# A change to a kernel

A Trainium2 kernel in raw Bass. Each change is traced through the code before it is run; then its result is given, and at the end why.

## The inputs

The reference program's inputs, by name, type and shape:

~~~text
x: float32 [3125, 128]
src: int32 [50000]
dst: int32 [50000]
edge_type_16: int32 [50000]
L0_gnn_eps: float32 [1]
L0_gnn_W1: float32 [128, 128]
L0_gnn_b1: float32 [128]
L0_gnn_W2: float32 [128, 128]
L0_gnn_b2: float32 [128]
L1_gnn_bases: float32 [8, 128, 128]
L1_gnn_coefficients: float32 [16, 8]
L1_gnn_w_self: float32 [128, 128]
~~~

## The kernel

This version passes the check below. Parts that the changes do not touch are left out, as marked.

~~~python
import numpy as np
import concourse.bass as bass
from concourse import mybir
from contextlib import ExitStack
F32 = mybir.dt.float32
F16 = mybir.dt.float16
BF16 = mybir.dt.bfloat16
I32 = mybir.dt.int32
ALU = mybir.AluOpType
ACT = mybir.ActivationFunctionType
AX = mybir.AxisListType
N_NODES, N_EDGES, D, N_REL, N_BASES = 3125, 50000, 128, 16, 8
P = 128
TILES = 25
NP = N_NODES // TILES
DIV_MUL, DIV_SHIFT = 5243, 17
EC = 400
EP = N_EDGES // EC
GROUPS = 4
SORTS = [(0, 0, 155, 11), (0, 155, 245, 11), (1, 0, 400, 13)]
COLS = [cols for _, _, cols, _ in SORTS]
GROUP = [group for _, _, _, group in SORTS]
RING = [GROUPS * group for group in GROUP]
MOST = [(EP * cols + TILES * (P - 1)) // P for cols in COLS]
ROUNDS = [-(-most // ring) for most, ring in zip(MOST, RING)]
CHUNKS = [rounds * ring for rounds, ring in zip(ROUNDS, RING)]
CHUNKS_BEFORE = [sum(CHUNKS[:s]) for s in range(3)]
COLS_BEFORE = [sum(COLS[:s]) for s in range(3)]
# ... lines 29 to 44 stand in the diff
        def sb(name, shape, dt):
            return ctx.enter_context(nc.sbuf_tensor(name, shape, dt))
        def sem(name):
            return ctx.enter_context(nc.semaphore(name))
        h_table = nc.dram_tensor("h_table", [N_NODES, D], F32).ap()
        z_table = nc.dram_tensor("z_table", [N_NODES * N_REL, D], F32).ap()
        iota_i = sb("iota_i", [P, BANK], I32)
# ... lines 52 to 57 stand in the diff
        ones = sb("ones", [P, P], F32)
        zeros_h = sb("zeros_h", [P, P], F16)
        w1_sb = sb("w1_sb", [D, D], F32)
        w2_sb = sb("w2_sb", [D, D], F32)
# ... lines 62 to 68 stand in the diff
        w_rel = sb("w_rel", [D, N_REL, D], F32)
        ends_i = [sb("dst_i", [EP, EC], I32), sb("src_i", [EP, EC], I32)]
        dst_i, src_i = ends_i
        type_i = sb("type_i", [EP, EC], I32)
        t0 = sb("t0", [EP, EC], I32)
        t1 = sb("t1", [EP, EC], I32)
        low_i = sb("low_i", [EP, EC], I32)
        tile_h = sb("tile_h", [EP, EC], F16)
        row_i = sb("row_i", [EP, EC], I32)
        member_flat = sb("member", [EP, TILES * EC], BF16)
# ... lines 79 to 86 stand in the diff
        adjust = sb("adjust", [EP, TILES], F32)
        need_i = sb("need_i", [P, TILES], I32)
        need_f = sb("need_f", [P, TILES], F32)
        upto = sb("upto", [P, TILES], F32)
# ... lines 91 to 99 stand in the diff
        pad_f = sb("pad_f", [P, WIDEST], F32)
        row_of = [sb(f"row_of{s}", [P, CHUNKS[s]], I32) for s in range(3)]
        key_of = [sb(f"key_of{s}", [P, CHUNKS[s]], F32) for s in range(3)]
        row_stage = sb("row_stage", [P, GROUPS, max(GROUP)], I32)
        gathered = sb("gathered", [P, max(RING), D], F32)
        node_hot = sb("node_hot", [P, max(HOTS), NP], F32)
        x_sb = sb("x_sb", [NP, TILES, D], F32)
        h_sb = sb("h_sb", [NP, TILES, D], F32)
        stats = sb("stats", [NP, TILES, 6], F32)
        mv = sb("mv", [NP, TILES, 2], F32)
# ... lines 110 to 119 stand in the diff
        USED = (TILES - BT * LASTB) * D
        pre_ps = ps[0:EP, 7, 448:448 + TILES]
        tot_ps = ps[:, 7, 480:480 + TILES]
        room = BANK - USED
        sort_regions = []
        for w in CHUNKS:
            parts = [(0, 0, w, ps[:, 7, 0:w]), (1, 0, min(w, room), ps[:, LASTB, USED:USED + min(w, room)])]
# ... lines 127 to 129 left out
        ld_edge, ld_x, ld_w, ld_c = sem("ld_edge"), sem("ld_x"), sem("ld_w"), sem("ld_c")
# ... lines 131 to 133 left out
        a = sem("a")
        count_ready = sem("count_ready")
        prefix_done = sem("prefix_done")
# ... lines 137 to 145 stand in the diff
        got = [[sem(f"got{l}_{g}") for g in range(GROUPS)] for l in range(3)]
        nhot_ready = sem("nhot_ready")
        nhot_used = sem("nhot_used")
        var_ready = sem("var_ready")
        sd_ready = sem("sd_ready")
        norm_ready = sem("norm_ready")
        h_ready = sem("h_ready")
        h_stored = sem("h_stored")
        rst_ready = sem("rst_ready")
        featT_ps = sem("featT_ps")
        featT_ready = sem("featT_ready")
        hid_ps = sem("hid_ps")
        hid_ready = sem("hid_ready")
        y_ps = sem("y_ps")
        y_used = sem("y_used")
        h2T_ps = sem("h2T_ps")
        h2T_ready = sem("h2T_ready")
        wsT_ps = sem("wsT_ps")
        wsT_ready = sem("wsT_ready")
        wrel_ready = sem("wrel_ready")
        z_ps = sem("z_ps")
        z_even, z_odd = sem("z_even"), sem("z_odd")
        z_stored = [sem(f"z_stored{s}") for s in range(4)]
# ... lines 169 to 172 left out
        x_rows = x.rearrange("(p t) d -> p t d", t=TILES)
        h_rows = h_table.rearrange("(p t) d -> p t d", t=TILES)
        z_rows = z_table.rearrange("(p t r) d -> p t (r d)", t=TILES, r=N_REL)
# ... lines 176 to 181 stand in the diff
            with nc.sync.Fori(0, ROUNDS[s]) as r:
                for g in range(GROUPS):
                    sp.wait_ge(nhot_used, r * RING[s] + (CHUNKS_BEFORE[s] + (g + 1) * GROUP[s] + RING[0] - RING[s]))
                    sp.dma_start(row_stage[:, g, 0:GROUP[s]],
                                 row_of[s][:, bass.ds(r * RING[s] + g * GROUP[s], GROUP[s])]).then_inc(staged[s][g], 16)
        @block.sync
        def _(sp):
            for t, d in ((dst_i, dst), (src_i, src), (type_i, etype)):
                sp.dma_start(t[:, :], d.rearrange("(p c) -> p c", c=EC)).then_inc(ld_edge, 16)
            for p0, p1 in PARTS:
                sp.dma_start(x_sb[p0:p1, :, :], x_rows[p0:p1, :, :]).then_inc(ld_x, 16)
            sp.dma_start(w1_sb[:, :], W1).then_inc(ld_w, 16)
# ... lines 194 to 200 stand in the diff
            sp.wait_ge(h_ready, 1)
            for p0, p1 in PARTS:
                sp.dma_start(h_rows[p0:p1, :, :], h_sb[p0:p1, :, :]).then_inc(h_stored, 16)
            stage_rows(sp, 0)
            stage_rows(sp, 1)
            for t in range(TILES):
                for half in range(2):
                    slot = (2 * t + half) % 4
                    if half == 0:
                        sp.wait_ge(z_even, t + 1)
                    else:
                        sp.wait_ge(z_odd, t + 1)
                    for p0, p1 in PARTS:
                        sp.dma_start(z_rows[p0:p1, t, half * 1024:(half + 1) * 1024],
                                     z_stage[p0:p1, slot, :]).then_inc(z_stored[slot], 16)
            stage_rows(sp, 2)
            for g in range(NBANK):
                sp.wait_ge(out_ready, g + 1)
                a0, a1 = groups[g]
                for p0, p1 in PARTS:
                    sp.dma_start(out_rows[p0:p1, a0:a1, :], x_sb[p0:p1, a0:a1, :]).then_inc(out_stored, 16)
            sp.wait_ge(out_stored, 32 * NBANK)
        @block.gpsimd
# ... lines 224 to 229 stand in the diff
                    for q in range(3):
                        pool.wait_ge(z_stored[q], 32 * ((2 * TILES - q + 3) // 4))
                with nc.gpsimd.Fori(0, ROUNDS[s]) as r:
                    for g in range(GROUPS):
                        if s < 2:
                            pool.wait_ge(h_stored, 32)
                        else:
                            pool.wait_ge(z_stored[3], 32 * ((2 * TILES - 3 + 3) // 4))
                        pool.wait_ge(staged[s][g], r * 16 + 16)
                        pool.sem_inc(begun, 1)
                        for i in range(GROUP[s]):
                            pool.indirect_dma_start(
                                gathered[:, g * GROUP[s] + i, :], None, table,
                                bass.IndirectOffsetOnAxis(ap=row_stage[:, g, i:i + 1], axis=0)).then_inc(got[s][g], 16)
        @block.scalar
        def _(act):
            done = 0
            def own(ins):
                nonlocal done
                ins.then_inc(a, 1)
                done += 1
                act.wait_ge(a, done)
            act.wait_ge(consts_done, 1)
            act.wait_ge(var_ready, 1)
# ... lines 254 to 290 stand in the diff
            def own(ins):
                nonlocal done
                ins.then_inc(v, 1)
                done += 1
                dve.wait_ge(v, done)
            V = nc.vector
            dve.wait_ge(iota_done, 2)
            V.tensor_copy(iota_f[:, :], iota_i[:, :])
            V.tensor_copy(iota_h[:, :], iota_i[:, :])
# ... lines 300 to 325 stand in the diff
                cs = slice(c0, c0 + cols)
                key = ends_i[l][:, cs]
                row = (src_i if l == 0 else row_i)[:, cs]
                low, scr0, scr1, spot = low_i[:, cs], t0[:, cs], t1[:, cs], pos_i[:, cs]
                member_f = member_flat[:, 0:TILES * cols]
                running_f = spare[0:EP, 0:TILES * cols]
# ... lines 332 to 337 stand in the diff
                own(V.scalar_tensor_tensor(tile_h[:, cs], low, -float(TILES), key, ALU.mult, ALU.add))
                for b in range(TILES):
                    last = V.tensor_scalar(member[:, b, :], tile_h[:, cs], float(b), None, ALU.is_equal)
                own(last)
                own(V.tensor_tensor_scan(running_f, member_f, member_f, 0.0, ALU.add, ALU.bypass))
# ... lines 343 to 355 left out
                V.tensor_scalar(tile_of[:, :], tile_of[:, :], float(TILES - 1), float(D), ALU.min, ALU.mult).then_inc(tileof_ready, 1)
# ... lines 357 to 359 left out
                own(V.tensor_tensor(adjust[:, :], adjust[:, :], running[:, :, cols - 1], ALU.subtract))
                for b in range(TILES):
                    last = V.scalar_tensor_tensor(running[:, b, :], running[:, b, :], adjust[:, b:b + 1], member[:, b, :],
                                                  ALU.add, ALU.mult)
                own(last)
                own(V.tensor_reduce(chunk_f[l][:, cs], running.rearrange("p b c -> p c b"), AX.X, ALU.add))
                own(V.tensor_copy(spot, chunk_f[l][:, cs]))
# ... lines 367 to 373 stand in the diff
                V.tensor_scalar(scr0, row, 255, 4, ALU.bitwise_and, ALU.logical_shift_left)
                own(V.tensor_scalar(scr1, low, 15, None, ALU.bitwise_and))
                own(V.scalar_tensor_tensor(code_b[l][:, cs], scr0, -2048.0, scr1, ALU.add, ALU.add))
# ... lines 377 to 396 stand in the diff
                V.tensor_scalar(pad_f[:, 0:w], pa, 0.0, BIG, ALU.is_equal, ALU.mult)
                for k, c0, c1, where in sort_regions[s]:
                    if k == 1:
                        last = V.tensor_scalar(s1[:, c0:c1], where, 2048.0, None, ALU.add)
                own(last)
                V.memset(ps[:, LASTB, USED:BANK], 0.0)
                own(V.tensor_scalar(s2[:, 0:w], s0[:, 0:w], 3, 8, ALU.logical_shift_right, ALU.logical_shift_left))
                own(V.tensor_scalar(row_of[s][:, :], s1[:, 0:w], 4, None, ALU.logical_shift_right))
                V.tensor_tensor(row_of[s][:, :], row_of[s][:, :], s2[:, 0:w], ALU.add).then_inc(decoded, 1)
                dve.wait_ge(decoded, s + 1)
                own(V.tensor_scalar(s0[:, 0:w], s0[:, 0:w], 7, 4, ALU.bitwise_and, ALU.logical_shift_left))
# ... lines 408 to 449 stand in the diff
            own(V.tensor_scalar(eps1[:, :], eps1[:, :], 1.0, None, ALU.add))
            dve.wait_ge(nhot_used, RING[0] + CHUNKS_BEFORE[2])
            for g, (a0, a1) in enumerate(groups):
# ... lines 453 to 480 stand in the diff
                                psf[0:NP, a0 * D:a1 * D].rearrange("p (t d) -> p t d", d=D), ALU.add).then_inc(out_ready, 1)
        @block.tensor
# ... lines 483 to 489 stand in the diff
            def rank_sums(l):
                pe.wait_ge(count_ready, l + 1)
                T.matmul(pre_ps, before[0:EP, 0:EP], count[:, :], start=True, stop=True)
                T.matmul(tot_ps, ones[0:EP, :], count[:, :], start=True, stop=True).then_inc(prefix_done, 1)
                pe.wait_ge(tileof_ready, l + 1)
                for q in range(-(-CHUNKS[l] // P)):
                    w = min(P, CHUNKS[l] - q * P)
# ... lines 497 to 594 stand in the diff
                for t in range(a0, a1):
                    last = T.matmul(ps[0:NP, g, (t - a0) * D:(t - a0 + 1) * D], h2T[:, t * NP:(t + 1) * NP], wsT[:, :],
                                    start=True, stop=True)
                last.then_inc(self_ps, 1)
# ... lines 599 to 605 stand in the diff
    import concourse.bacc as _bacc
    from concourse.bass_utils import run_bass_kernel_spmd as _run
# ... lines 608 to 617 left out
~~~

## The check

Each version is built for the chip and then run in the instruction-level simulator with its race detector on. The run must end, and the outputs must be finite and agree with the reference within bounds. A version can fail by a data race, a semaphore race, a deadlock, NaN or inf, wrong values, a read of memory that it has not written, or a refusal by the build. The simulator fills memory that was never written with NaN and refuses most reads of bytes that still belong to an earlier tile.

## Change 1, to the kernel above

~~~diff
--- before.py
+++ after.py
@@ -29,16 +29,22 @@
 WIDEST = max(CHUNKS)
 HOTS = [2 * group for group in GROUP]
 GROW = 16
-SORT_BUFS = 5
-SORT_PER_ROUND = [0] + [COLS[s] // ROUNDS[s - 1] // SORT_BUFS * SORT_BUFS for s in (1, 2)]
-SORT_AHEAD = [COLS[0]] + [COLS[s] - ROUNDS[s - 1] * SORT_PER_ROUND[s] for s in (1, 2)]
-SORT_IN_GROUP = [[n * (g + 1) // GROUPS - n * g // GROUPS for g in range(GROUPS)] for n in SORT_PER_ROUND]
+BATCH = 5
+RUN = BATCH + 1
+BATCH_BUFS = 2
+BESIDE_ROUNDS = [0, 4, 5]
+BATCHES_IN_GROUP = [0] + [COLS[s] // (BATCH * GROUPS * BESIDE_ROUNDS[s]) for s in (1, 2)]
+PER_ROUND = [n * GROUPS for n in BATCHES_IN_GROUP]
+AHEAD = [COLS[s] // BATCH - BESIDE_ROUNDS[s] * PER_ROUND[s] for s in range(3)]
+BATCHES_BEFORE = [c // BATCH for c in COLS_BEFORE]
+assert all(n % BATCH_BUFS == 0 for n in PER_ROUND) and all(c % BATCH == 0 for c in COLS)
 BIG = 1000.0
 BANK = 512
 BT = BANK // D
 NBANK = -(-TILES // BT)
 SPLIT = 112
 EPS = 1e-5
+Z_LAG = 6
 def build(nc, x, src, dst, etype, eps, W1, b1, W2, b2, bases, coef, w_self, out):
     ctx = ExitStack()
     with ctx:
@@ -52,6 +58,7 @@
         pidx_i = sb("pidx_i", [P, 4], I32)
         iota_f = sb("iota_f", [P, BANK], F32)
         iota_h = sb("iota_h", [P, BANK], F16)
+        iota_run = sb("iota_run", [P, P, RUN], F16)
         pidx = sb("pidx", [P, 4], F32)
         ident = sb("ident", [P, P], F32)
         before = sb("before", [P, P], F32)
@@ -62,7 +69,7 @@
         ws_sb = sb("ws_sb", [D, D], F32)
         wsT = sb("wsT", [D, D], F32)
         b1_sb = sb("b1_sb", [D, 1], F32)
-        b2_sb = sb("b2_sb", [1, D], F32)
+        b2_sb = sb("b2_sb", [NP, 1, D], F32)
         eps1 = sb("eps1", [P, 1], F32)
         coef_sb = sb("coef_sb", [P, N_REL * N_BASES], F32)
         bases_sb = sb("bases_sb", [D, N_BASES, D], F32)
@@ -79,8 +86,8 @@
         spare = sb("spare", [P, TILES * EC], F32)
         pos_i = sb("pos_i", [EP, EC], I32)
         chunk_f = [sb(f"chunk_f{l}", [EP, EC], F32) for l in range(2)]
-        place_f = [sb(f"place_f{l}", [EP, EC], F32) for l in range(2)]
-        code_a = [sb(f"code_a{l}", [EP, EC], F32) for l in range(2)]
+        place_h = [sb(f"place_h{l}", [EP, EC + RUN - BATCH], F16) for l in range(2)]
+        code_a = [sb(f"code_a{l}", [EP, EC + RUN - BATCH], F16) for l in range(2)]
         code_b = [sb(f"code_b{l}", [EP, EC], F32) for l in range(2)]
         count = sb("count", [EP, TILES], F32)
         lower = sb("lower", [EP, TILES], F32)
@@ -91,9 +98,10 @@
         le_scr = sb("le_scr", [P, TILES], F32)
         tile_of = sb("tile_of", [P, 4], F32)
         tile_off = [sb(f"tile_off{s}", [1, ROUNDS[s] * GROUPS, GROW], I32) for s in range(3)]
-        chunk_hot = sb("chunk_hot", [EP, SORT_BUFS, WIDEST], F16)
-        place_hot = sb("place_hot", [EP, SORT_BUFS, P], F16)
-        place_val = sb("place_val", [EP, SORT_BUFS, 2, P], F16)
+        chunk_hot = sb("chunk_hot", [EP, BATCH_BUFS, BATCH, WIDEST], F16)
+        place_hot = sb("place_hot", [EP, BATCH_BUFS, P, RUN], F16)
+        place_val_a = sb("place_val_a", [EP, BATCH_BUFS, P, RUN], F16)
+        place_val_b = sb("place_val_b", [EP, BATCH_BUFS, BATCH, P], F16)
         s0 = sb("s0", [P, WIDEST], I32)
         s1 = sb("s1", [P, WIDEST], I32)
         s2 = sb("s2", [P, WIDEST], I32)
@@ -110,10 +118,12 @@
         sd = sb("sd", [NP, TILES], F32)
         rstd = sb("rstd", [NP, TILES], F32)
         epsc = sb("epsc", [P, 1], F32)
+        w_part = spare[:, 7400:7400 + N_REL * D].rearrange("p (r d) -> p r d", d=D)
         z_stage = spare[0:NP, 0:4 * 1024].rearrange("p (s n) -> p s n", s=4)
         h2T = spare[:, 4096:4096 + TILES * NP]
-        featT = spare[:, 7400:8400].rearrange("p (s n) -> p s n", s=2)
-        hidT = spare[:, 8400:9400].rearrange("p (s n) -> p s n", s=2)
+        featT = spare[:, 7400:7900]
+        hidT = spare[:, 7900:8400]
+        y_sum = spare[0:NP, 8400:8400 + BT * D].rearrange("p (t d) -> p t d", d=D)
         ps = ctx.enter_context(nc.psum_tensor("ps", [P, 8, BANK], F32))
         psf = ps[:, :, :].rearrange("p b c -> p (b c)")
         LASTB = NBANK - 1
@@ -137,9 +147,10 @@
         tileof_ready = sem("tileof_ready")
         tilerow_done = sem("tilerow_done")
         toff_ready = sem("toff_ready")
-        hot_ready = sem("hot_ready")
+        place_ready = sem("place_ready")
+        chunk_ready = sem("chunk_ready")
         val_ready = sem("val_ready")
-        hot_used = sem("hot_used")
+        batch_used = sem("batch_used")
         decoded = sem("decoded")
         staged = [[sem(f"staged{l}_{g}") for g in range(GROUPS)] for l in range(3)]
         begun = sem("begun")
@@ -176,6 +187,30 @@
         out_rows = out.rearrange("(p t) d -> p t d", t=TILES)
         PARTS = ((0, SPLIT), (SPLIT, NP))
         groups = [(BT * g, min(TILES, BT * (g + 1))) for g in range(NBANK)]
+        def z_half(n):
+            return psf[0:NP, (4 + 2 * (n % 2)) * BANK:(6 + 2 * (n % 2)) * BANK]
+        def batches_ahead(engine, s, sort_batch):
+            buf = BATCHES_BEFORE[s]
+            turns = AHEAD[s] // BATCH_BUFS
+            if turns:
+                with engine.Fori(0, turns) as r:
+                    for b in range(BATCH_BUFS):
+                        sort_batch(s, r * BATCH_BUFS + b, (buf + b) % BATCH_BUFS)
+            for b in range(turns * BATCH_BUFS, AHEAD[s]):
+                sort_batch(s, b, (buf + b) % BATCH_BUFS)
+        def rounds(engine, s, group_work, sort_batch):
+            beside = BESIDE_ROUNDS[s + 1] if s < 2 else 0
+            if beside:
+                with engine.Fori(0, beside) as r:
+                    for g in range(GROUPS):
+                        group_work(s, g, r)
+                        for b in range(g * BATCHES_IN_GROUP[s + 1], (g + 1) * BATCHES_IN_GROUP[s + 1]):
+                            sort_batch(s + 1, r * PER_ROUND[s + 1] + (AHEAD[s + 1] + b),
+                                       (BATCHES_BEFORE[s + 1] + AHEAD[s + 1] + b) % BATCH_BUFS)
+            if beside < ROUNDS[s]:
+                with engine.Fori(beside, ROUNDS[s]) as r:
+                    for g in range(GROUPS):
+                        group_work(s, g, r)
         block = ctx.enter_context(nc.Block())
         def stage_rows(sp, s):
             sp.wait_ge(decoded, s + 1)
@@ -194,7 +229,7 @@
             sp.dma_start(w2_sb[:, :], W2).then_inc(ld_w, 16)
             sp.dma_start(ws_sb[:, :], w_self).then_inc(ld_w, 16)
             sp.dma_start(b1_sb[:, :], b1.rearrange("(p o) -> p o", o=1)).then_inc(ld_w, 16)
-            sp.dma_start(b2_sb[:, :], b2.rearrange("(o d) -> o d", o=1)).then_inc(ld_w, 16)
+            sp.dma_start(b2_sb[:, 0, :], b2.rearrange("(o d) -> o d", o=1).to_broadcast([NP, D])).then_inc(ld_w, 16)
             sp.dma_start(eps1[:, :], eps.rearrange("(o d) -> o d", o=1).to_broadcast([P, 1])).then_inc(ld_w, 16)
             sp.dma_start(coef_sb[:, :], coef.rearrange("(o r) b -> o (r b)", o=1).to_broadcast([P, N_REL * N_BASES])).then_inc(ld_c, 16)
             sp.dma_start(bases_sb[:, :, :], bases.rearrange("b i o -> i b o")).then_inc(ld_c, 16)
@@ -224,6 +259,15 @@
         def _(pool):
             pool.iota(iota_i[:, :], [[1, BANK]], base=0, channel_multiplier=0).then_inc(iota_done, 1)
             pool.iota(pidx_i[:, :], [[P, 4]], base=0, channel_multiplier=1).then_inc(iota_done, 1)
+            pool.wait_ge(ld_c, 32)
+            for b in range(N_BASES):
+                base = bases_sb[:, b:b + 1, :].to_broadcast([D, N_REL, D])
+                share = coef_sb[:, :].rearrange("p (r b) -> p r b", b=N_BASES)[:, :, b:b + 1].to_broadcast([D, N_REL, D])
+                pool.tensor_tensor((w_part if b else w_rel)[:, :, :], base, share, ALU.mult).then_inc(wrel_ready, 1)
+                if b:
+                    pool.wait_ge(wrel_ready, 2 * b)
+                    pool.tensor_tensor(w_rel[:, :, :], w_rel[:, :, :], w_part[:, :, :], ALU.add).then_inc(wrel_ready, 1)
+                    pool.wait_ge(wrel_ready, 2 * b + 1)
             for s in range(3):
                 table = h_table if s < 2 else z_table
                 if s == 2:
@@ -254,37 +298,52 @@
             nc.scalar.activation(sd[:, :], mv[:, :, 1], ACT.Sqrt, bias=epsc[0:NP, :]).then_inc(sd_ready, 1)
             act.wait_ge(norm_ready, 1)
             nc.scalar.activation(h_sb[:, :, :], h_sb[:, :, :], ACT.Relu).then_inc(h_ready, 1)
-            def sort_column(s, col, n, b):
-                act.wait_ge(hot_ready, n)
-                l = SORTS[s][0]
-                for k, code in enumerate((code_a, code_b)):
-                    last = nc.scalar.activation(place_val[:, b, k, :], place_hot[:, b, :], ACT.Copy,
-                                                scale=code[l][:, bass.ds(col, 1)])
-                last.then_inc(val_ready, 1)
-            for s in range(3):
-                c0 = SORTS[s][1]
-                with nc.scalar.Fori(0, COLS[s] // SORT_BUFS) as r:
-                    for b in range(SORT_BUFS):
-                        sort_column(s, r * SORT_BUFS + (c0 + b), r * SORT_BUFS + (COLS_BEFORE[s] + b + 1), b)
-            for g, (a0, a1) in enumerate(groups):
-                w = (a1 - a0) * NP
-                act.wait_ge(featT_ps, g + 1)
-                nc.scalar.copy(featT[:, g % 2, 0:w], ps[:, g % 2, 0:w]).then_inc(featT_ready, 1)
-                act.wait_ge(hid_ps, g + 1)
-                nc.scalar.activation(hidT[:, g % 2, 0:w], ps[:, 2 + g % 2, 0:w], ACT.Relu, bias=b1_sb[:, :]).then_inc(hid_ready, 1)
-            act.wait_ge(var_ready, 2)
-            nc.scalar.activation(sd[:, :], mv[:, :, 1], ACT.Sqrt, bias=epsc[0:NP, :]).then_inc(sd_ready, 1)
-            act.wait_ge(norm_ready, 2)
-            nc.scalar.activation(h_sb[:, :, :], h_sb[:, :, :], ACT.Relu).then_inc(h_ready, 1)
-            for g, (a0, a1) in enumerate(groups):
-                act.wait_ge(h2T_ps, g + 1)
-                nc.scalar.copy(h2T[:, a0 * NP:a1 * NP], ps[:, g % 2, 0:(a1 - a0) * NP]).then_inc(h2T_ready, 1)
-            for t in range(TILES):
-                n = 2 * t + 1
-                act.wait_ge(z_ps, n + 1)
-                if n >= 4:
-                    act.wait_ge(z_stored[n % 4], 32 * (n // 4))
-                nc.scalar.copy(z_stage[:, n % 4, :], psf[0:NP, (n % 4) * 1024:(n % 4 + 1) * 1024]).then_inc(z_odd, 1)
+            def sort_batch(s, batch, buf):
+                l, c0, _, _ = SORTS[s]
+                act.wait_ge(place_ready, batch + (BATCHES_BEFORE[s] + 1))
+                for i in range(BATCH):
+                    nc.scalar.activation(place_val_b[:, buf, i, :], place_hot[:, buf, :, i], ACT.Copy,
+                                         scale=code_b[l][:, bass.ds(batch * BATCH + (c0 + i), 1)]).then_inc(val_ready, 1)
+            batches_ahead(nc.scalar, 0, sort_batch)
+            for s in (1, 2):
+                batches_ahead(nc.scalar, s, sort_batch)
+                with nc.scalar.Fori(0, BESIDE_ROUNDS[s]) as r:
+                    for b in range(PER_ROUND[s]):
+                        sort_batch(s, r * PER_ROUND[s] + (AHEAD[s] + b), (BATCHES_BEFORE[s] + AHEAD[s] + b) % BATCH_BUFS)
+            for step in range(NBANK + Z_LAG):
+                g = step
+                if 0 <= g < NBANK:
+                    act.wait_ge(featT_ps, g + 1)
+                    w = (groups[g][1] - groups[g][0]) * NP
+                    nc.scalar.copy(featT[:, 0:w], ps[:, g % 2, 0:w]).then_inc(featT_ready, 1)
+                g = step - 1
+                if 0 <= g < NBANK:
+                    act.wait_ge(hid_ps, g + 1)
+                    w = (groups[g][1] - groups[g][0]) * NP
+                    nc.scalar.activation(hidT[:, 0:w], ps[:, 2, 0:w], ACT.Relu, bias=b1_sb[:, :]).then_inc(hid_ready, 1)
+                g = step - 3
+                if 0 <= g < NBANK:
+                    a0, a1 = groups[g]
+                    act.wait_ge(var_ready, g + 2)
+                    nc.scalar.activation(sd[:, a0:a1], mv[:, a0:a1, 1], ACT.Sqrt, bias=epsc[0:NP, :]).then_inc(sd_ready, 1)
+                g = step - 4
+                if 0 <= g < NBANK:
+                    a0, a1 = groups[g]
+                    act.wait_ge(norm_ready, g + 2)
+                    nc.scalar.activation(h_sb[:, a0:a1, :], h_sb[:, a0:a1, :], ACT.Relu).then_inc(h_ready, 1)
+                g = step - 5
+                if 0 <= g < NBANK:
+                    a0, a1 = groups[g]
+                    act.wait_ge(h2T_ps, g + 1)
+                    nc.scalar.copy(h2T[:, a0 * NP:a1 * NP], ps[:, g % 2, 0:(a1 - a0) * NP]).then_inc(h2T_ready, 1)
+                g = step - Z_LAG
+                if 0 <= g < NBANK:
+                    for t in range(*groups[g]):
+                        n = 2 * t + 1
+                        act.wait_ge(z_ps, n + 1)
+                        if n >= 4:
+                            act.wait_ge(z_stored[n % 4], 32 * (n // 4))
+                        nc.scalar.copy(z_stage[:, n % 4, :], z_half(n)).then_inc(z_odd, 1)
         @block.vector
         def _(dve):
             done = 0
@@ -300,26 +359,31 @@
             V.memset(ones[:, :], 1.0)
             V.memset(zeros_h[:, :], 0.0)
             V.memset(epsc[:, :], EPS)
+            for l in range(2):
+                V.memset(place_h[l][:, :], 0.0)
+                V.memset(code_a[l][:, :], 0.0)
+            V.tensor_copy(iota_run[:, :, :],
+                          iota_i[:, 0:P].rearrange("p (v o) -> p v o", o=1).to_broadcast([P, P, RUN]))
             own(V.tensor_copy(pidx[:, :], pidx_i[:, :]))
             V.tensor_scalar(ident[:, :], iota_f[:, 0:P], pidx[:, 0:1], None, ALU.is_equal)
             V.tensor_scalar(before[:, :], iota_f[:, 0:P], pidx[:, 0:1], None, ALU.is_gt).then_inc(consts_done, 1)
-            def layer_norm(stage):
-                own(V.bn_aggr(mv[:, 0, :], stats[:, 0, :]))
-                for t in range(1, TILES):
-                    last = V.bn_aggr(mv[:, t, :], stats[:, t, :])
-                last.then_inc(var_ready, 1)
-                dve.wait_ge(var_ready, stage + 1)
-                dve.wait_ge(sd_ready, stage + 1)
-                own(V.reciprocal(rstd[:, :], sd[:, :]))
-                for t in range(TILES):
+            def norm(n, a0, a1):
+                dve.wait_ge(sd_ready, n + 1)
+                own(V.reciprocal(rstd[:, a0:a1], sd[:, a0:a1]))
+                for t in range(a0, a1):
                     last = V.tensor_scalar(h_sb[:, t, :], x_sb[:, t, :], mv[:, t, 0:1], rstd[:, t:t + 1],
                                            ALU.subtract, ALU.mult)
                 last.then_inc(norm_ready, 1)
+            def mean_var(a0, a1):
+                for t in range(a0, a1):
+                    last = V.bn_stats(stats[:, t, :], x_sb[:, t, :])
+                own(last)
+                for t in range(a0, a1):
+                    last = V.bn_aggr(mv[:, t, :], stats[:, t, :])
+                last.then_inc(var_ready, 1)
             dve.wait_ge(ld_x, 32)
-            for t in range(TILES):
-                last = V.bn_stats(stats[:, t, :], x_sb[:, t, :])
-            own(last)
-            layer_norm(0)
+            mean_var(0, TILES)
+            norm(0, 0, TILES)
             dve.wait_ge(ld_edge, 48)
             def rank(s):
                 l, c0, cols, _ = SORTS[s]
@@ -332,6 +396,7 @@
                 member = member_f.rearrange("p (b c) -> p b c", c=cols)
                 running = running_f.rearrange("p (b c) -> p b c", c=cols)
                 if l == 1:
+                    dve.wait_ge(wrel_ready, 2 * N_BASES - 1)
                     own(V.scalar_tensor_tensor(row, dst_i[:, cs], float(N_REL), type_i[:, cs], ALU.mult, ALU.add))
                 own(V.tensor_scalar(scr0, key, float(DIV_MUL), None, ALU.mult))
                 own(V.tensor_scalar(low, scr0, DIV_SHIFT, None, ALU.logical_shift_right))
@@ -367,7 +432,7 @@
                 V.tensor_scalar(scr0, spot, 7, None, ALU.logical_shift_right)
                 own(V.tensor_scalar(scr1, spot, P - 1, None, ALU.bitwise_and))
                 V.tensor_copy(chunk_f[l][:, cs], scr0)
-                own(V.tensor_copy(place_f[l][:, cs], scr1))
+                own(V.tensor_copy(place_h[l][:, cs], scr1))
                 V.tensor_scalar(scr0, row, 8, 3, ALU.logical_shift_right, ALU.logical_shift_left)
                 own(V.tensor_scalar(scr1, low, 4, None, ALU.logical_shift_right))
                 own(V.scalar_tensor_tensor(code_a[l][:, cs], scr0, 1.0, scr1, ALU.add, ALU.add))
@@ -377,20 +442,23 @@
                 dve.wait_ge(tilerow_done, s + 1)
                 V.tensor_copy(tile_off[s][:, :, 0:GROUP[s]],
                               ps[0:1, 7, 0:CHUNKS[s]].rearrange("p (g i) -> p g i", i=GROUP[s])).then_inc(toff_ready, 1)
-            def sort_column(s, col, n, b):
-                l = SORTS[s][0]
-                dve.wait_ge(hot_used, n)
-                V.tensor_scalar(chunk_hot[:, b, 0:CHUNKS[s]], iota_h[0:EP, 0:CHUNKS[s]], chunk_f[l][:, bass.ds(col, 1)],
-                                None, ALU.is_equal)
-                V.tensor_scalar(place_hot[:, b, :], iota_h[0:EP, 0:P], place_f[l][:, bass.ds(col, 1)],
-                                None, ALU.is_equal).then_inc(hot_ready, 1)
-            def sort_ahead(s):
-                c0 = SORTS[s][1]
-                with nc.vector.Fori(0, SORT_AHEAD[s] // SORT_BUFS) as r:
-                    for b in range(SORT_BUFS):
-                        sort_column(s, r * SORT_BUFS + (c0 + b), r * SORT_BUFS + (COLS_BEFORE[s] + b + 1), b)
+            def sort_batch(s, batch, buf):
+                l, c0, _, _ = SORTS[s]
+                dve.wait_ge(batch_used, batch + (BATCHES_BEFORE[s] + 1))
+                run = bass.ds(batch * BATCH + c0, RUN)
+                V.tensor_tensor(place_hot[:, buf, :, :], iota_run[0:EP, :, :],
+                                place_h[l][:, run].rearrange("p (o c) -> p o c", o=1).to_broadcast([EP, P, RUN]),
+                                ALU.is_equal).then_inc(place_ready, 1)
+                dve.wait_ge(place_ready, batch + (BATCHES_BEFORE[s] + 1))
+                V.tensor_tensor(place_val_a[:, buf, :, :], place_hot[:, buf, :, :],
+                                code_a[l][:, run].rearrange("p (o c) -> p o c", o=1).to_broadcast([EP, P, RUN]),
+                                ALU.mult)
+                for i in range(BATCH):
+                    V.tensor_scalar(chunk_hot[:, buf, i, 0:CHUNKS[s]], iota_h[0:EP, 0:CHUNKS[s]],
+                                    chunk_f[l][:, bass.ds(batch * BATCH + (c0 + i), 1)],
+                                    None, ALU.is_equal).then_inc(chunk_ready, 1)
             def decode(s):
-                dve.wait_ge(hot_used, SORT_BUFS + COLS_BEFORE[s] + COLS[s])
+                dve.wait_ge(batch_used, BATCH_BUFS + BATCHES_BEFORE[s] + COLS[s] // BATCH)
                 w = CHUNKS[s]
                 pa = ps[:, 7, 0:w]
                 own(V.tensor_scalar(s0[:, 0:w], pa, -1.0, 0.0, ALU.add, ALU.max))
@@ -408,42 +476,20 @@
                 own(V.tensor_scalar(s1[:, 0:w], s1[:, 0:w], 15, None, ALU.bitwise_and))
                 own(V.tensor_tensor(pad_f[:, 0:w], pad_f[:, 0:w], s0[:, 0:w], ALU.add))
                 own(V.tensor_tensor(key_of[s][:, :], pad_f[:, 0:w], s1[:, 0:w], ALU.add))
-            def node_hots(s):
-                with nc.vector.Fori(0, ROUNDS[s]) as r:
-                    col = 0
-                    for g in range(GROUPS):
-                        dve.wait_ge(nhot_used, r * RING[s] + (CHUNKS_BEFORE[s] + (g + 1) * GROUP[s] + RING[0] - HOTS[s]))
-                        for i in range(GROUP[s]):
-                            k = g * GROUP[s] + i
-                            V.tensor_scalar(node_hot[:, k % HOTS[s], :], iota_f[:, 0:NP], key_of[s][:, bass.ds(r * RING[s] + k, 1)],
-                                            None, ALU.is_equal).then_inc(nhot_ready, 1)
-                        if s < 2:
-                            n, ahead = SORT_PER_ROUND[s + 1], SORT_AHEAD[s + 1]
-                            for _ in range(SORT_IN_GROUP[s + 1][g]):
-                                sort_column(s + 1, r * n + (SORTS[s + 1][1] + ahead + col),
-                                            r * n + (COLS_BEFORE[s + 1] + ahead + col + 1), col % SORT_BUFS)
-                                col += 1
+            def node_hots(s, g, r):
+                dve.wait_ge(nhot_used, r * RING[s] + (CHUNKS_BEFORE[s] + (g + 1) * GROUP[s] + RING[0] - HOTS[s]))
+                for i in range(GROUP[s]):
+                    k = g * GROUP[s] + i
+                    V.tensor_scalar(node_hot[:, k % HOTS[s], :], iota_f[:, 0:NP], key_of[s][:, bass.ds(r * RING[s] + k, 1)],
+                                    None, ALU.is_equal).then_inc(nhot_ready, 1)
             rank(0)
-            sort_ahead(0)
+            batches_ahead(nc.vector, 0, sort_batch)
             decode(0)
-            rank(1)
-            sort_ahead(1)
-            node_hots(0)
-            decode(1)
-            rank(2)
-            sort_ahead(2)
-            node_hots(1)
-            decode(2)
-            dve.wait_ge(ld_c, 32)
-            with nc.vector.Fori(0, N_REL) as r:
-                pass_ = V.tensor_scalar(w_rel[:, bass.ds(r, 1), :], bases_sb[:, 0:1, :], coef_sb[:, bass.ds(r * N_BASES, 1)],
-                                        None, ALU.mult)
-                pass_.then_inc(wrel_ready, 1)
-                for b in range(1, N_BASES):
-                    dve.wait_ge(wrel_ready, r * N_BASES + b)
-                    V.scalar_tensor_tensor(w_rel[:, bass.ds(r, 1), :], bases_sb[:, b:b + 1, :],
-                                           coef_sb[:, bass.ds(r * N_BASES + b, 1)], w_rel[:, bass.ds(r, 1), :],
-                                           ALU.mult, ALU.add).then_inc(wrel_ready, 1)
+            for s in (1, 2):
+                rank(s)
+                batches_ahead(nc.vector, s, sort_batch)
+                rounds(nc.vector, s - 1, node_hots, sort_batch)
+                decode(s)
             dve.wait_ge(wsT_ps, 1)
             V.tensor_copy(wsT[:, :], ps[:, 7, 0:D]).then_inc(wsT_ready, 1)
             dve.wait_ge(ld_w, 96)
@@ -453,28 +499,34 @@
                 V.scalar_tensor_tensor(h_sb[:, a0:a1, :], h_sb[:, a0:a1, :], eps1[0:NP, :],
                                        psf[0:NP, a0 * D:a1 * D].rearrange("p (t d) -> p t d", d=D),
                                        ALU.mult, ALU.add).then_inc(rst_ready, 1)
-            for g, (a0, a1) in enumerate(groups):
-                dve.wait_ge(y_ps, g + 1)
-                own(V.scalar_tensor_tensor(x_sb[:, a0:a1, :],
-                                           ps[0:NP, 4 + g % 2, 0:(a1 - a0) * D].rearrange("p (t d) -> p t d", d=D),
-                                           0.0, x_sb[:, a0:a1, :], ALU.max, ALU.add))
-                for t in range(a0, a1):
-                    last = V.bn_stats(stats[:, t, :], x_sb[:, t, :])
-                last.then_inc(y_used, 1)
-                dve.wait_ge(y_used, g + 1)
-            layer_norm(1)
-            for t in range(TILES):
-                n = 2 * t
-                dve.wait_ge(z_ps, n + 1)
-                if n >= 4:
-                    dve.wait_ge(z_stored[n % 4], 32 * (n // 4))
-                V.tensor_copy(z_stage[:, n % 4, :], psf[0:NP, (n % 4) * 1024:(n % 4 + 1) * 1024]).then_inc(z_even, 1)
+            for step in range(NBANK + Z_LAG):
+                g = step - 2
+                if 0 <= g < NBANK:
+                    a0, a1 = groups[g]
+                    y = y_sum[:, 0:a1 - a0, :]
+                    dve.wait_ge(y_ps, g + 1)
+                    V.tensor_tensor(y, ps[0:NP, 3, 0:(a1 - a0) * D].rearrange("p (t d) -> p t d", d=D),
+                                    b2_sb[:, :, :].to_broadcast([NP, a1 - a0, D]), ALU.add).then_inc(y_used, 1)
+                    dve.wait_ge(y_used, g + 1)
+                    own(V.scalar_tensor_tensor(x_sb[:, a0:a1, :], y, 0.0, x_sb[:, a0:a1, :], ALU.max, ALU.add))
+                    mean_var(a0, a1)
+                g = step - 3
+                if 0 <= g < NBANK:
+                    norm(g + 1, *groups[g])
+                g = step - Z_LAG
+                if 0 <= g < NBANK:
+                    for t in range(*groups[g]):
+                        n = 2 * t
+                        dve.wait_ge(z_ps, n + 1)
+                        if n >= 4:
+                            dve.wait_ge(z_stored[n % 4], 32 * (n // 4))
+                        V.tensor_copy(z_stage[:, n % 4, :], z_half(n)).then_inc(z_even, 1)
             for g, (a0, a1) in enumerate(groups):
                 dve.wait_ge(self_ps, g + 1)
                 V.tensor_tensor(x_sb[:, a0:a1, :], x_sb[:, a0:a1, :],
                                 ps[0:NP, g, 0:(a1 - a0) * D].rearrange("p (t d) -> p t d", d=D), ALU.add).then_inc(self_used, 1)
             dve.wait_ge(self_used, NBANK)
-            node_hots(2)
+            rounds(nc.vector, 2, node_hots, sort_batch)
             dve.wait_ge(nhot_used, RING[0] + sum(CHUNKS))
             for g, (a0, a1) in enumerate(groups):
                 V.tensor_tensor(x_sb[:, a0:a1, :], x_sb[:, a0:a1, :],
@@ -483,7 +535,7 @@
         def _(pe):
             T = nc.tensor
             pe.sem_inc(nhot_used, RING[0])
-            pe.sem_inc(hot_used, SORT_BUFS)
+            pe.sem_inc(batch_used, BATCH_BUFS)
             pe.wait_ge(consts_done, 1)
             def zero_bank(b):
                 return T.matmul(ps[:, b, :], zeros_h[:, :], iota_h[:, :], start=True, stop=False, skip_group_check=True)
@@ -497,98 +549,92 @@
                     last = T.matmul(ps[0:1, 7, q * P:q * P + w], tile_of[:, q:q + 1], ident[:, 0:w], start=True, stop=True)
                 last.then_inc(tilerow_done, 1)
                 pe.wait_ge(toff_ready, l + 1)
-            def sort_column(s, n, b):
-                pe.wait_ge(val_ready, n)
-                for k, c0, c1, where in sort_regions[s]:
-                    last = T.matmul(where, place_val[:, b, k, :], chunk_hot[:, b, c0:c1], start=False, stop=False,
-                                    skip_group_check=True)
-                last.then_inc(hot_used, 1)
-            def sort_ahead(s):
-                with nc.tensor.Fori(0, SORT_AHEAD[s] // SORT_BUFS) as r:
-                    for b in range(SORT_BUFS):
-                        sort_column(s, r * SORT_BUFS + (COLS_BEFORE[s] + b + 1), b)
-            def add_up(s):
-                with nc.tensor.Fori(0, ROUNDS[s]) as r:
-                    col = 0
-                    for g in range(GROUPS):
-                        _, offs = nc.values_load_multi_w_load_instructions(
-                            tile_off[s][0:1, bass.ds(r * GROUPS + g, 1), 0:GROUP[s]].rearrange("p g i -> p (g i)"),
-                            engines=[mybir.EngineType.PE], min_val=0, max_val=(TILES - 1) * D,
-                            skip_runtime_bounds_check_because="tile_of is cut to the last tile")
-                        pe.wait_ge(got[s][g], r * (16 * GROUP[s]) + 16 * GROUP[s])
-                        for i in range(GROUP[s]):
-                            k = g * GROUP[s] + i
-                            pe.wait_ge(nhot_ready, r * RING[s] + (CHUNKS_BEFORE[s] + k + 1))
-                            T.matmul(psf[0:NP, bass.ds(offs[i], D)], node_hot[:, k % HOTS[s], :], gathered[:, k, :],
-                                     start=False, stop=False, skip_group_check=True).then_inc(nhot_used, 1)
-                        if s < 2:
-                            for _ in range(SORT_IN_GROUP[s + 1][g]):
-                                sort_column(s + 1, r * SORT_PER_ROUND[s + 1] + (COLS_BEFORE[s + 1] + SORT_AHEAD[s + 1] + col + 1),
-                                            col % SORT_BUFS)
-                                col += 1
+            def sort_batch(s, batch, buf):
+                for i in range(BATCH):
+                    n = batch * BATCH + (COLS_BEFORE[s] + i + 1)
+                    pe.wait_ge(chunk_ready, n)
+                    for k, c0, c1, where in sort_regions[s]:
+                        if k:
+                            pe.wait_ge(val_ready, n)
+                        val = place_val_b[:, buf, i, :] if k else place_val_a[:, buf, :, i]
+                        last = T.matmul(where, val, chunk_hot[:, buf, i, c0:c1], start=False, stop=False,
+                                        skip_group_check=True)
+                last.then_inc(batch_used, 1)
+            def add_up(s, g, r):
+                _, offs = nc.values_load_multi_w_load_instructions(
+                    tile_off[s][0:1, bass.ds(r * GROUPS + g, 1), 0:GROUP[s]].rearrange("p g i -> p (g i)"),
+                    engines=[mybir.EngineType.PE], min_val=0, max_val=(TILES - 1) * D,
+                    skip_runtime_bounds_check_because="tile_of is cut to the last tile")
+                pe.wait_ge(got[s][g], r * (16 * GROUP[s]) + 16 * GROUP[s])
+                for i in range(GROUP[s]):
+                    k = g * GROUP[s] + i
+                    pe.wait_ge(nhot_ready, r * RING[s] + (CHUNKS_BEFORE[s] + k + 1))
+                    T.matmul(psf[0:NP, bass.ds(offs[i], D)], node_hot[:, k % HOTS[s], :], gathered[:, k, :],
+                             start=False, stop=False, skip_group_check=True).then_inc(nhot_used, 1)
             rank_sums(0)
             for b in range(8):
                 zero_bank(b)
-            sort_ahead(0)
+            batches_ahead(nc.tensor, 0, sort_batch)
             for s in (1, 2):
                 pe.wait_ge(decoded, s)
                 rank_sums(s)
                 zero_bank(7)
-                sort_ahead(s)
-                add_up(s - 1)
+                batches_ahead(nc.tensor, s, sort_batch)
+                rounds(nc.tensor, s - 1, add_up, sort_batch)
             pe.wait_ge(decoded, 3)
             pe.wait_ge(ld_w, 96)
             T.transpose(ps[:, 7, 0:D], ws_sb[:, :], ident[:, :]).then_inc(wsT_ps, 1)
             pe.wait_ge(wsT_ready, 1)
-            pe.wait_ge(rst_ready, NBANK)
-            def turn(g):
-                a0, a1 = groups[g]
-                for t in range(a0, a1):
-                    last = T.transpose(ps[:, g % 2, (t - a0) * NP:(t - a0 + 1) * NP], h_sb[:, t, :], ident[0:NP, 0:NP])
-                last.then_inc(featT_ps, 1)
-            def first(g):
-                w = (groups[g][1] - groups[g][0]) * NP
-                pe.wait_ge(featT_ready, g + 1)
-                T.matmul(ps[:, 2 + g % 2, 0:w], w1_sb[:, :], featT[:, g % 2, 0:w], start=True, stop=True).then_inc(hid_ps, 1)
-            def second(g):
-                a0, a1 = groups[g]
-                pe.wait_ge(hid_ready, g + 1)
-                if g >= 2:
-                    pe.wait_ge(y_used, g - 1)
-                for t in range(a0, a1):
-                    c = (t - a0) * D
-                    T.matmul(ps[0:NP, 4 + g % 2, c:c + D], hidT[:, g % 2, (t - a0) * NP:(t - a0 + 1) * NP], w2_sb[:, :],
-                             start=True, stop=False)
-                    last = T.matmul(ps[0:NP, 4 + g % 2, c:c + D], ones[0:1, 0:NP], b2_sb[:, :], start=False, stop=True)
-                last.then_inc(y_ps, 1)
-            for g in range(NBANK + 2):
-                if g < NBANK:
-                    turn(g)
-                if 1 <= g <= NBANK:
-                    first(g - 1)
-                if g >= 2:
-                    second(g - 2)
-            pe.wait_ge(h_ready, 2)
-            for g, (a0, a1) in enumerate(groups):
-                if g >= 2:
-                    pe.wait_ge(h2T_ready, g - 1)
-                for t in range(a0, a1):
-                    last = T.transpose(ps[:, g % 2, (t - a0) * NP:(t - a0 + 1) * NP], h_sb[:, t, :], ident[0:NP, 0:NP])
-                last.then_inc(h2T_ps, 1)
-            pe.wait_ge(h2T_ready, NBANK)
-            pe.wait_ge(wrel_ready, N_REL * N_BASES)
-            for n in range(2 * TILES):
-                t, half = divmod(n, 2)
-                m = n - 4
-                if m >= 0:
-                    if m % 2 == 0:
-                        pe.wait_ge(z_even, m // 2 + 1)
-                    else:
-                        pe.wait_ge(z_odd, m // 2 + 1)
-                for q in range(2):
-                    last = T.matmul(ps[0:NP, (n % 4) * 2 + q, :], h2T[:, t * NP:(t + 1) * NP],
-                                    w_rel[:, half * 8 + q * 4:half * 8 + q * 4 + 4, :], start=True, stop=True)
-                last.then_inc(z_ps, 1)
+            pe.wait_ge(wrel_ready, 2 * N_BASES - 1)
+            for step in range(NBANK + Z_LAG):
+                g = step
+                if 0 <= g < NBANK:
+                    a0, a1 = groups[g]
+                    pe.wait_ge(rst_ready, g + 1)
+                    if g >= 7:
+                        pe.wait_ge(h2T_ready, g - 6)
+                    for t in range(a0, a1):
+                        last = T.transpose(ps[:, g % 2, (t - a0) * NP:(t - a0 + 1) * NP], h_sb[:, t, :], ident[0:NP, 0:NP])
+                    last.then_inc(featT_ps, 1)
+                g = step - 2
+                if 0 <= g < NBANK:
+                    a0, a1 = groups[g]
+                    pe.wait_ge(hid_ready, g + 1)
+                    pe.wait_ge(rst_ready, min(NBANK, g + 4))
+                    if g:
+                        pe.wait_ge(y_used, g)
+                    for t in range(a0, a1):
+                        c = (t - a0) * D
+                        last = T.matmul(ps[0:NP, 3, c:c + D], hidT[:, (t - a0) * NP:(t - a0 + 1) * NP], w2_sb[:, :],
+                                        start=True, stop=True)
+                    last.then_inc(y_ps, 1)
+                g = step - 1
+                if 0 <= g < NBANK:
+                    w = (groups[g][1] - groups[g][0]) * NP
+                    pe.wait_ge(rst_ready, min(NBANK, g + 3))
+                    pe.wait_ge(featT_ready, g + 1)
+                    if g:
+                        pe.wait_ge(hid_ready, g)
+                    T.matmul(ps[:, 2, 0:w], w1_sb[:, :], featT[:, 0:w], start=True, stop=True).then_inc(hid_ps, 1)
+                g = step - 5
+                if 0 <= g < NBANK:
+                    a0, a1 = groups[g]
+                    pe.wait_ge(h_ready, g + 2)
+                    pe.wait_ge(featT_ready, min(NBANK, step))
+                    for t in range(a0, a1):
+                        last = T.transpose(ps[:, g % 2, (t - a0) * NP:(t - a0 + 1) * NP], h_sb[:, t, :], ident[0:NP, 0:NP])
+                    last.then_inc(h2T_ps, 1)
+                g = step - Z_LAG
+                if 0 <= g < NBANK:
+                    pe.wait_ge(h2T_ready, g + 1)
+                    for t in range(*groups[g]):
+                        for half in range(2):
+                            if t:
+                                pe.wait_ge(z_odd if half else z_even, t)
+                            for q in range(2):
+                                last = T.matmul(z_half(half)[:, q * BANK:(q + 1) * BANK], h2T[:, t * NP:(t + 1) * NP],
+                                                w_rel[:, half * 8 + q * 4:half * 8 + q * 4 + 4, :], start=True, stop=True)
+                            last.then_inc(z_ps, 1)
             pe.wait_ge(z_even, TILES)
             pe.wait_ge(z_odd, TILES)
             for g, (a0, a1) in enumerate(groups):
@@ -599,7 +645,7 @@
             pe.wait_ge(self_used, NBANK)
             for b in range(NBANK):
                 zero_bank(b)
-            add_up(2)
+            rounds(nc.tensor, 2, add_up, sort_batch)
 _INS = ["x", "src", "dst", "edge_type_16", "L0_gnn_eps", "L0_gnn_W1", "L0_gnn_b1", "L0_gnn_W2", "L0_gnn_b2",
         "L1_gnn_bases", "L1_gnn_coefficients", "L1_gnn_w_self"]
 def kernel(**inputs):
~~~

### Trace

1. The diff in order.
- Constants: BATCH=5, RUN=6, BATCH_BUFS=2, BESIDE_ROUNDS, AHEAD, Z_LAG=6.
- SBUF: `iota_run`, `b2_sb` as [NP,1,D], f16 `place_h`/`code_a` one column wider, batched `chunk_hot`, `place_hot`, `place_val_a`, `place_val_b`.
- `spare` views: `w_part` at 7400..9448, single-slot `featT` (7400..7900) and `hidT` (7900..8400), `y_sum` (8400..8912).
- Semaphores: `place_ready`, `chunk_ready`, `batch_used` replace `hot_ready`, `hot_used`.
- Helpers `z_half`, `batches_ahead`, `rounds`.
- Sync: broadcast load of `b2_sb`. Pool: builds `w_rel`, counting `wrel_ready`.
- ACT, DVE and PE: batched sorting, then a software-pipelined tail of NBANK+Z_LAG steps using PSUM banks 0-1 (transposes), 2 (hidden), 3 (y) and 4-7 (z).

2. Numbers. CHUNKS = 176, 264, 416; ROUNDS = 4, 6, 8; NBANK = 7. BATCHES_IN_GROUP = 0, 3, 4; PER_ROUND = 0, 12, 16; AHEAD = 31, 49-48=1, 80-80=0; BATCHES_BEFORE = 0, 31, 80. Both asserts hold. `rounds` for s=0 covers 0..4 beside; for s=1, 0..5 beside and round 5 alone; for s=2, all eight rounds alone. Buffer parity: batch 30 uses buffer 0, batch 31 uses 31%2=1, batch 32 uses 0, batch 79 uses 1, batch 80 uses 0. Consistent.

3. Does SBUF still fit? In bytes per partition: iotas, pidx and `iota_run` 6,688; ident, before, ones and zeros_h 1,792; weights, b2, coef, bases and w_rel 15,360; seven int edge arrays and `tile_h` 12,000; member 20,000; spare 40,000; pos, chunk_f, place_h, code_a and code_b 11,208; pad, row_of, key_of and row_stage 8,720; gathered and node_hot 39,624; x and h 25,600; tile_off 4,608; hot buffers 8,320+3,072+3,072+2,560=17,024; s0 to s2 4,992; small arrays about 1,730. The total is about 209,350 bytes of the about 208 KiB the Trainium skill's SBUF page gives as usable. Padding each of about 70 tensors by 31 bytes would still give under 211,600. It fits.

4. Sort pipeline. DVE waits `batch_used` >= n+1, seeded with 2, so batch n starts only after batch n-2 has finished on PE. ACT reads `place_hot` after `place_ready`, and PE waits `val_ready` n for every column before its last matmul, so `batch_used` also covers ACT's reads. `place_val_a` has no increment of its own, but the later `chunk_ready` on the same FIFO vector queue covers it. `val_ready` and `chunk_ready` both count columns, matching `batch * BATCH + COLS_BEFORE + i + 1`. No overlap or starvation appears.

5. Is the sixth column written? For s=0 the last run reads columns 150..155; column 155 is not yet ranked, but `V.memset(place_h[l]...)` and `V.memset(code_a[l]...)` filled it. For c0+cols=400 the run ends at index 400, inside width 401. PE uses only i<5.

6. Are f16 codes exact? `code_a` is at most 195*8+7+1=1568; `code_b` lies in -2048..2047. Both are integers within f16's exact range.

7. Pool's `w_rel`. Product b=0 gives 1; each later b gives two increments with waits 2b and 2b+1, ending at 15 = 2*N_BASES-1. Each add sees both operands. `w_part` at 7400..9448 meets `running_f` only in rank(2) (10,000 columns; rank(1) uses 6,125), and `dve.wait_ge(wrel_ready, 2 * N_BASES - 1)` precedes that. PE also waits 15 before the tail.

8. Tail banks 2 and 3. Hidden g=0 waits rst_ready 3, y g=0 waits rst_ready 4, so the old sums in those banks have been read. Later trips wait `hid_ready` g and `y_used` g. Closed. For z, n=2t waits `z_even` t and n=2t+1 waits `z_odd` t before reusing the half; also sound.

9. `hidT` is now one slot. PE issues y(g) before hidden(g+1) in the same step, so `hid_ps` = g+2 implies y(g) has finished reading; ACT's write of hidT for g+1 follows that wait. The reversed order on PE protects it.

10. `featT` is also one slot. Does anything protect hidden(g)'s read? Run by hand:
- PE step 0: transposes group 0 into bank 0, `featT_ps`=1.
- ACT step 0: waits 1, writes `featT[:, 0:500]`, `featT_ready`=1.
- PE step 1: transposes group 1 into bank 1, and its last transpose raises `featT_ps` to 2. Only then comes `T.matmul(ps[:, 2, 0:w], w1_sb[:, :], featT[:, 0:w]...)` for g=0, after `featT_ready` 1.
- ACT step 1: `act.wait_ge(featT_ps, g + 1)` with value 2, then `nc.scalar.copy(featT[:, 0:w], ps[:, g % 2, 0:w])` over the same 500 columns. Its `hid_ps` 1 wait stands after this copy.

So the write needs only the transposes, and nothing orders it after the matmul that reads group 0. The removed form alternated `featT[:, g % 2, ...]`. PE can even be delayed by `pe.wait_ge(rst_ready, 3)` while ACT is free to write. At a middle trip, step 4, ACT writes group 4 on `featT_ps` 5 while PE's hidden(3) reads group 3: the same gap. At step 7 there is no ACT featT copy, so hidden(6) is safe.

11. Banks 0-1 between featT and h2T. At step 5, h2T g=0 goes to bank 0, after `featT_ready` 5; that covers group 4. At step 6, featT group 6 also goes to bank 0. Its guard is `if g >= 7: pe.wait_ge(h2T_ready, g - 6)`, and g never exceeds 6, so the guard never runs. The wait on h2T_ready 1 stands in the later Z_LAG part of step 6. ACT's copy `ps[:, 0, 0:500]` after `h2T_ps` 1 therefore meets PE's transpose into `ps[:, 0, 0:125]` unordered. The Trainium skill's PSUM page says two engines in one bank and quadrant at once is an error, not an arbitration. A second gap.

12. Remaining places. y_sum: `y_used` is waited for before its read, and DVE alone uses it. `z_stage` (0..4096) and h2T (4096..7221) are disjoint from featT. Norm of group g starts only after y(g), so PE has long read that h_sb group. No cycle of waits shows up in the three step loops.

13. Weighing. The sort part and Pool's weights close, and the build has no visible cause to refuse. The featT overwrite of step 10 is unordered on every schedule and is met at the first pipelined step; the bank 0 overlap follows at step 6. Values could also go wrong, but the race detector should speak first. The forecast is a data race on `featT`.

Verdict before the run: it fails with a data race (chance of passing: 4 in 100).

### Result

The version failed with a data race.

~~~text
PsumBankConflict: PSUM bank conflict (core 0): DVE READ(ps) and the earlier PE WRITE(ps) both use PSUM bank 6, partitions 0-31, and nothing orders them: the earlier instruction is PE instruction #2465 and engine DVE is only synchronized with PE instructions through #2443.
Prior Instruction I-8288 :  PE Matmult out=[dt.float32@ps_set:R[PE_tmp_8286][[4096, 125], [1, 128]]] in=[dt.float32@gathered_set+5504:[[6656, 128], [1, 128]], dt.float32@node_hot_set+2625:[[3250, 128], [1, 125]]] start_tensor_calc=False stop_tensor_calc=False tile_size=(128, 128) tile_position=(0, 0)  update:S[nhot_used]++1
Current Instruction I-5020 : DVE TensorScalarPtr out=[dt.int32@s1_set:[[416, 128], [1, 384]]] in=[dt.float32@ps_set+3200:[[4096, 128], [1, 384]], 2048] op0=AluOpType.add reverse0=False op1=AluOpType.bypass reverse1=False apply_transpose=False is_tensor_scalar_addr=False is_scalar_tensor_tensor=False is_tensor_tensor_scan=False negate_second_output=False 
~~~

## Trying a fix

The DVE reads `ps` from 3200 = 6*512+128 over 384 columns, so this is `decode(2)` reading its second region in bank 6. The PE matmul reads `gathered` column 5504/128 = 43 and hot slot 2625/125 = 21: the last matmul of `add_up` for sort 1. `BESIDE_ROUNDS[2] = 5` leaves its sixth round without batches, so the final `batch_used` precedes that round. `node_hots` waits only to 22 matmuls before the end, matching 2465 - 2443. Sums may enter bank 6. The decode needs all earlier sums: `nhot_used` at `RING[0] + CHUNKS_BEFORE[s]`. A wait in `decode` keeps the shorter beside loop. Steps 10 and 11 found two more missing orders: `hid_ps` before the `featT` overwrite, and `h2T_ready` before group 6 reuses bank 0.

~~~diff
--- before.py
+++ after.py
@@ -315,4 +315,6 @@
                 if 0 <= g < NBANK:
                     act.wait_ge(featT_ps, g + 1)
+                    if g:
+                        act.wait_ge(hid_ps, g)
                     w = (groups[g][1] - groups[g][0]) * NP
                     nc.scalar.copy(featT[:, 0:w], ps[:, g % 2, 0:w]).then_inc(featT_ready, 1)
@@ -460,4 +462,5 @@
             def decode(s):
                 dve.wait_ge(batch_used, BATCH_BUFS + BATCHES_BEFORE[s] + COLS[s] // BATCH)
+                dve.wait_ge(nhot_used, RING[0] + CHUNKS_BEFORE[s])
                 w = CHUNKS[s]
                 pa = ps[:, 7, 0:w]
@@ -592,6 +595,6 @@
                     a0, a1 = groups[g]
                     pe.wait_ge(rst_ready, g + 1)
-                    if g >= 7:
-                        pe.wait_ge(h2T_ready, g - 6)
+                    if g >= 6:
+                        pe.wait_ge(h2T_ready, g - 5)
                     for t in range(a0, a1):
                         last = T.transpose(ps[:, g % 2, (t - a0) * NP:(t - a0 + 1) * NP], h_sb[:, t, :], ident[0:NP, 0:NP])
~~~

The decode waits reach 44, 220 and 484, exactly the seed plus finished sums, and none needs later DVE work. `hid_ps` g comes from a matmul needing only copy g-1, so the new ACT wait closes the overwrite without a cycle. `h2T_ready` 1 needs only step 5 work, so group 6 can proceed. No space is added. The remaining risk is a tail fault that the first stop hid, in the z stores or a left-out line. Chance of passing: 83 in 100.

The patched version passed the check.

The run confirms the patched version in the simulator, not on a chip. The patch cures the bank 6 fault; decode now gives up overlap with the last 22 matmuls, and each `featT` copy its overlap with the preceding hidden matmul. The `hid_ps` and `h2T_ready` hunks were not tested alone, so neither is proven. "needing only copy g-1" is false: that matmul also waits on `rst_ready` and, after the first, on `hid_ready`.

## Why change 1 failed

The deciding rule is the Trainium skill's PSUM page: two engines in one bank and quadrant at once raise an error, even at disjoint columns, with wrong reads, so a chip is exposed whenever they overlap (not run). The old kernel also waited only for sort completions, but it sorted beside every round and put columns after the last group's matmuls, so `hot_used` covered them in PE order.

The trace in hindsight. The verdict, a data race, was right. The cause was wrong: step 10 decided it on `featT`, while the run stopped on `decode(2)`.

Step 13, "The sort part and Pool's weights close", is false for the sort part. Step 4's "No overlap or starvation appears" holds for the batch buffers it followed; it did not follow the sorted result to `decode(2)`. Step 13's forecast that the race reported would be the one on `featT` is also false, since `decode(2)` precedes those steps. Step 2 had noted "round 5 alone" without following it to the decode.

The races of steps 10 and 11 stand in the failing version's code, though its run did not reach them. The patched version has neither: ACT waits `hid_ps` before the next `featT` copy, and `if g >= 6` waits `h2T_ready` 1 at g=6. No run shows either race by itself.

To carry over. When interleaved work is redistributed over fewer loop rounds, check each wait on its completion count that also covered the host loop's last matmuls: recount what PE still issues after the final increment and which PSUM banks it writes.
